# A change to a kernel

A Trainium2 kernel in raw Bass. Each change is traced through the code before it is run; then its result is given, and at the end why.

## The inputs

From the reference program:

~~~python
kernel_name = 'mk_flamingo_gated_d1_seqx_r8_d6c229'
~~~

The reference program's inputs, by name, type and shape:

~~~text
x: float32 [4, 256, 256]
ctx_2048: float32 [4, 256, 256]
g_xattn: float32 [1]
g_ffn: float32 [1]
L0_ffn_gate_w: float32 [8, 256]
L0_ffn_shared_gate_w: float32 [1, 256]
L0_ffn_wg: float32 [8, 176, 256]
L0_ffn_wu: float32 [8, 176, 256]
L0_ffn_wd: float32 [8, 256, 176]
L0_ffn_swg: float32 [704, 256]
L0_ffn_swu: float32 [704, 256]
L0_ffn_swd: float32 [256, 704]
~~~

## The kernel

This version passes the check below. Parts that the changes do not touch are left out, as marked.

~~~python
from contextlib import ExitStack
import concourse.bass as bass
from concourse import mybir
P = 128
B, S, D = 4, 256, 256
T = B * S
TILES = T // P
HALVES = 2
HT = TILES // HALVES
HN = HT * P
HB = B // HALVES
BT = S // P
KC = D // P
E, TOP = 8, 4
EI, SI = 176, 704
ROWS = E * EI + SI
FULL = ROWS // P
LAST = ROWS - FULL * P
UNITS = FULL + 1
MOE = E * EI // P
assert E * EI % P == 0
SHORT = UNITS - MOE - 1
ORDER = [*range(MOE, UNITS), *range(MOE)]
SEGMENTS = [[(e, max(e * EI - c * P, 0), min((e + 1) * EI - c * P, P)) for e in range(E)
             if e * EI < (c + 1) * P and (e + 1) * EI > c * P] for c in range(MOE)]
RING = 12
G = E + 1
GP = G + 1
GU = 2 * KC * P
WC = GU + D
GUL = KC * P
LN_EPS = 1e-5
FP8_MAX, ACT_EPS, W_EPS = 448.0, 1e-4, 1e-6
MAGIC = 2.0 ** 20
EXP_BITS = 0x7F800000
LEAST = 1.5 * 2.0 ** -6
F32, F32R = mybir.dt.float32, mybir.dt.float32r
BF16, I32 = mybir.dt.bfloat16, mybir.dt.int32
ALU = mybir.AluOpType
ACT = mybir.ActivationFunctionType
AX = mybir.AxisListType
def flamingo_gated_block(nc, xs, ctx_t, g_x, g_f, gate_t, w_full, w_last, out_t):
    rows_dram = nc.dram_tensor("rows_dram", (HALVES, G, HN), F32).ap()
    with ExitStack() as stack:
        def sb(name, shape, dt=F32):
            return stack.enter_context(nc.sbuf_tensor(name, shape, dt))
        def sem(name):
            return stack.enter_context(nc.semaphore(name))
        x = sb("x", [P, TILES, D])
        xc = sb("xc", [P, TILES, KC, P])
        xm = sb("xm", [P, TILES, KC, P], BF16)
        xq = sb("xq", [P, TILES, KC, P], BF16)
        xqt = sb("xqt", [P, B, KC, S], BF16)
        cw = sb("cw", [P, B, KC, 2, P])
        cm = sb("cm", [P, B, KC, 2, P], BF16)
        c_exp = sb("c_exp", [P, KC * 2 * P])
        cq = sb("cq", [P, B, KC, 2 * P], BF16)
        y2 = sb("y2", [P, TILES, D])
        x1 = x
        x1t = sb("x1t", [P, KC, T])
        h_hi = sb("h_hi", [P, KC, T], F32R)
        h_lo = sb("h_lo", [P, KC, T], F32R)
# ... lines 63 to 85 left out
        CB = HB * KC * 2
# ... lines 87 to 91 left out
        scl_c = sb("scl_c", [P, HALVES, CB])
# ... lines 93 to 106 left out
        rank = sb("rank", [P, HT, E])
        wsum = sb("wsum", [P, HT, 2])
        comb = sb("comb", [P, HT, G])
        comb_rows = sb("comb_rows", [G, HN])
        eye = sb("eye", [P, P])
        eye_b = sb("eye_b", [P, P], BF16)
        bank = [stack.enter_context(nc.psum_tensor(f"bank{i}", [P, HN], F32)) for i in range(8)]
        GATE = bank[0]
        UP = bank[1:3]
        OUT = bank[3:5]
        P0, P1, P2 = bank[5:8]
        BLK = (P0, P0)
        QT = (GATE, OUT[0])
        ATT = ((UP[0], UP[1]), None, (P0, P2), (P0, P2))
# ... lines 121 to 124 left out
        LOGIT = (P0, P1)
        LOGIT_T = (P2, P0)
        COMBT = (P1, P2)
# ... lines 128 to 138 left out
        factors_filled = sem("factors_filled")
        consts, ident_filled, gate_zeroed = sem("consts"), sem("ident_filled"), sem("gate_zeroed")
        tanh_done, gate_hi_done, gate_split = sem("tanh_done"), sem("gate_hi_done"), sem("gate_split")
        dve_did = sem("dve_did")
        ctx_amax, ctx_amax_t, ctx_blk = sem("ctx_amax"), sem("ctx_amax_t"), sem("ctx_blk")
        ctx_spread, ctx_scales = sem("ctx_spread"), sem("ctx_scales")
        ctx_scaled = sem("ctx_scaled")
        magic_done = sem("magic_done")
        cq_ready = [sem(f"cq_ready{b}") for b in range(B)]
        deq_parts, deq_ready = sem("deq_parts"), sem("deq_ready")
        logits_ready, logits_copied, logits_t = sem("logits_ready"), sem("logits_copied"), sem("logits_t")
        lg_ready, ex_in_ready, ex_ready = sem("lg_ready"), sem("ex_in_ready"), sem("ex_ready")
        comb_done, comb_psum, rows_ready = sem("comb_done"), sem("comb_psum"), sem("rows_ready")
        mean_ready, mean1_ready = sem("mean_ready"), sem("mean1_ready")
        var_ready, root_ready, centred = sem("var_ready"), sem("root_ready"), sem("centred")
        mul_x_ready, x_scaled = sem("mul_x_ready"), sem("x_scaled")
        xq_ready, xqt_psum, xqt_ready = sem("xq_ready"), sem("xqt_psum"), sem("xqt_ready")
# ... lines 156 to 170 left out
        def attended(b):
            return (1, 3, 4, 5)[b]
        def att_view(b, k, jj):
            return ATT1[jj][k][:, 0:D] if b == 1 else ATT[b][k][:, jj * D:(jj + 1) * D]
        def tiles(b):
            return range(BT * b, BT * (b + 1))
        def tile_slice(b):
            return slice(BT * b, BT * (b + 1))
        def qt_view(b):
            return QT[b][:].bitcast(BF16)[:, 0:KC * S].rearrange("p (k t) -> p k t", k=KC)
        def a_slot(n):
            return 2 if n == 2 * UNITS - 1 else n % 2
        def d_of(w, last, n):
            return last[:] if n == 2 * UNITS - 1 else w[:, n % 2, GU:WC]
        def d_hi(n, k):
            return d_of(w_hi, d_hi_last, n)[:, k * P:(k + 1) * P]
        def d_lo(n, k):
            return d_of(w_lo, d_lo_last, n)[:, k * P:(k + 1) * P]
        def number(h, i):
            return UNITS * h + i
        def ups(n):
            return n + 1 - (n // UNITS) - (1 if n % UNITS >= SHORT else 0)
        def mixes(n):
            return MOE * (n // UNITS) + max(0, n % UNITS - SHORT)
        block = stack.enter_context(nc.Block())
        @block.sync
        def _(sp):
            def load_x(b):
                sp.dma_start(x[:, tile_slice(b), :], xs[:, tile_slice(b), :]).then_inc(x_landed[b], 16)
            def load_w(n):
                c, slot = ORDER[n % UNITS], n % RING
                if n >= RING:
                    sp.wait_ge(d_lo_done, n - RING + 1)
                    sp.wait_ge(gu_lo_done, n - RING + 1)
                if c < FULL:
                    sp.dma_start(w_raw[:, slot, :], w_full[c]).then_inc(w_landed[slot], 16)
                else:
                    sp.dma_start(w_raw[:, slot, 0:GUL + D], w_last).then_inc(w_landed[slot], 16)
            def spread_rows(h):
                sp.wait_ge(rows_ready, h + 1)
                sp.dma_start(rows_dram[h], comb_rows[:]).then_inc(rows_stored, 16)
                sp.wait_ge(rows_stored, 16 * (h + 1))
                if h == 1:
                    sp.wait_ge(out_read, 2)
                sp.dma_start(sg_b[:], rows_dram[h, E:G, :].to_broadcast((P, HN))).then_inc(sg_landed, 16)
                for c in range(MOE):
                    if h == 1:
                        sp.wait_ge(mixed_done, c + 1)
                    for e, lo, hi in SEGMENTS[c]:
                        sp.dma_start(mix_b[lo:hi, c, :], rows_dram[h, e:e + 1, :].to_broadcast((hi - lo, HN)))\
                            .then_inc(mix_landed[c], 16)
            def transpose_xq(b):
                sp.wait_ge(xq_ready, b + 1)
                for jj, j in enumerate(tiles(b)):
                    for k in range(KC):
                        sp.dma_start(xqt[:, b, k, jj * P:(jj + 1) * P], xq[:, j, k, :], transpose=True).then_inc(xqt_landed[b - HB], 16)
            for b in range(HB):
                sp.dma_start(x[:, BT * b:BT * b + 1, :], xs[:, BT * b:BT * b + 1, :]).then_inc(x_landed[b], 16)
                sp.dma_start(cw[:, b, 0], ctx_t[:, b, 0]).then_inc(ctx_landed[b], 16)
            sp.wait_ge(gate_zeroed, 1)
            sp.dma_start(gate_raw[:, :, 0:GP], gate_t).then_inc(gate_w_landed, 16)
            sp.dma_start(g_raw[:, 0:1], g_x.to_broadcast((P, 1))).then_inc(gates_landed, 16)
            sp.dma_start(g_raw[:, 1:2], g_f.to_broadcast((P, 1))).then_inc(gates_landed, 16)
            load_w(0)
            load_w(1)
            load_x(2)
            load_x(3)
            for b in (2, 3):
                sp.dma_start(cw[:, b], ctx_t[:, b]).then_inc(ctx_landed[b], 16)
            for n in range(2, RING):
                load_w(n)
# ... lines 242 to 249 left out
            for k in range(KC):
                sp.wait_ge(fin_done, k + 1)
                sp.dma_start(out_t[k, :, 0:HN], fin[:, k, :]).then_inc(stored, 16)
            load_w(RING + UNITS + 1)
            spread_rows(1)
            for n in range(RING + UNITS + 2, 2 * UNITS):
                load_w(n)
            sp.wait_ge(fin_done, KC + 1)
            sp.dma_start(out_t[0, :, HN:T], fin[:, 0, :]).then_inc(stored, 16)
            sp.wait_ge(fin_done, KC + 2)
            sp.dma_start(out_t[1, :, HN:HN + S], fin[:, 1, 0:S]).then_inc(stored, 16)
            sp.wait_ge(stored, 16 * (HALVES * KC + 1))
        @block.gpsimd
        def _(pool):
            nc.gpsimd.memzero(gate_raw[:]).then_inc(gate_zeroed, 1)
            nc.gpsimd.memset(eye[:], 0.0).then_inc(ident_filled, 1)
            nc.gpsimd.memset(factors[:, 0, :], 1.0)
            nc.gpsimd.memset(factors[:, 1, :], (ACT_EPS / FP8_MAX) ** 2)
            nc.gpsimd.memset(halves[:, 0, :], -0.5)
            nc.gpsimd.memset(halves[:, 1, :], 0.5).then_inc(factors_filled, 1)
            pool.wait_ge(ident_filled, 1)
            nc.gpsimd.affine_select(out=eye[:], in_=eye[:], compare_op=ALU.not_equal, fill=1.0, base=0,
                                    pattern=[[-1, P]], channel_multiplier=1).then_inc(ident_filled, 1)
            nc.gpsimd.memset(earlier[:], 0.0).then_inc(ident_filled, 1)
            nc.gpsimd.memset(blk_w[:], 0.0)
            pool.wait_ge(ident_filled, 3)
            nc.gpsimd.affine_select(out=earlier[:], in_=earlier[:], compare_op=ALU.is_ge, fill=1.0, base=0,
                                    pattern=[[-1, E], [1, E]], channel_multiplier=0)
            nc.gpsimd.tensor_copy(eye_b[:], eye[:]).then_inc(consts, 1)
            def roots(b):
                pool.wait_ge(var_ready, b + 1)
                nc.gpsimd.tensor_tensor(root[:, b], ve[:, b], halves[:], ALU.pow).then_inc(root_ready, 1)
            def dequant_parts(h):
                bs = slice(HB * h, HB * (h + 1))
                pool.wait_ge(mul_x_ready, HB * (h + 1))
                nc.gpsimd.tensor_tensor(deq_x[:, bs], safe_x[:, HT * h:HT * (h + 1)].rearrange("p (b j) k -> p b j k", b=HB),
                                        root[:, bs, 0, :].unsqueeze(3).to_broadcast((P, HB, BT, KC)), ALU.mult)
                pool.wait_ge(ctx_scales, h + 1)
                pool.wait_ge(tanh_done, 1)
                nc.gpsimd.tensor_scalar(back_g[:, h, :], safe_c[:, h, :], -1.0 / FP8_MAX, g_tanh[:, 0:1], ALU.mult, ALU.mult)\
                    .then_inc(deq_parts, 1)
            def dequant_scales(h):
                by_batch = (P, HB, BT, 2)
                back = back_g[:, h, :].rearrange("p (b k n) -> p b k n", b=HB, k=KC)
                pool.wait_ge(deq_parts, h + 1)
                for k in range(KC):
                    last = nc.gpsimd.tensor_tensor(
                        deq[:, HT * h:HT * (h + 1), k, :].rearrange("p (b j) n -> p b j n", b=HB),
                        deq_x[:, HB * h:HB * (h + 1), :, k].unsqueeze(3).to_broadcast(by_batch),
                        back[:, :, k, :].unsqueeze(2).to_broadcast(by_batch), ALU.mult)
                last.then_inc(deq_ready, 1)
            def inverse_std1(b):
                pool.wait_ge(var1_ready, b + 1)
                nc.gpsimd.tensor_tensor(rstd1[:, tile_slice(b)], ve1[:, tile_slice(b)], halves[:, 0, :], ALU.pow)\
                    .then_inc(rstd1_ready, 1)
            def residual_sum_0():
                pool.wait_ge(part0_done, 1)
                pool.wait_ge(res0_ready, 1)
                for j in tiles(0):
                    nc.gpsimd.tensor_tensor(x1[:, j, :], x1[:, j, :], y2[:, j, :], ALU.add).then_inc(x1_ready[0], 1)
            def low_gu(n):
                cols = GUL if n % UNITS == SHORT else GU
                pool.wait_ge(gu_hi_done, n + 1)
                nc.gpsimd.tensor_tensor(w_lo[:, n % 2, 0:cols], w_raw[:, n % RING, 0:cols],
                                        w_hi[:, n % 2, 0:cols].bitcast(F32), ALU.subtract).then_inc(gu_lo_done, 1)
            def low_first(which):
                cols = slice(which * KC * P, (which + 1) * KC * P)
                pool.wait_ge(gu_hi_done, 1)
                nc.gpsimd.tensor_tensor(w_lo[:, 0, cols], w_raw[:, 0, cols], w_hi[:, 0, cols].bitcast(F32), ALU.subtract)\
                    .then_inc(gate_lo_done if which == 0 else gu_lo_done, 1)
            def low_d(n):
                at = GUL if n % UNITS == SHORT else GU
                pool.wait_ge(d_hi_done, n + 1)
                nc.gpsimd.tensor_tensor(d_of(w_lo, d_lo_last, n), w_raw[:, n % RING, at:at + D],
                                        d_of(w_hi, d_hi_last, n).bitcast(F32), ALU.subtract).then_inc(d_lo_done, 1)
            def low_gate_w():
                pool.wait_ge(gate_hi_done, 1)
                nc.gpsimd.tensor_tensor(gate_hl[:, :, GP:2 * GP], gate_raw[:, :, 0:GP], gate_hl[:, :, 0:GP].bitcast(F32),
                                        ALU.subtract).then_inc(gate_split, 1)
            def weights(n):
                low_gu(n + 1)
                low_d(n)
            roots(0)
            roots(1)
            dequant_parts(0)
            dequant_scales(0)
            pool.wait_ge(cq_ready[1], 1)
            low_first(0)
            residual_sum_0()
            low_gate_w()
            inverse_std1(0)
            inverse_std1(1)
            pool.wait_ge(y2_ready, 2)
            low_first(1)
            weights(0)
            weights(1)
            weights(2)
# ... lines 347 to 376 left out
        def _(a):
            for b in range(HB):
                a.dma_start(x[:, BT * b + 1:BT * (b + 1), :], xs[:, BT * b + 1:BT * (b + 1), :])\
                    .then_inc(x_second_landed[b], 16)
                a.dma_start(cw[:, b, 1], ctx_t[:, b, 1]).then_inc(ctx_landed[b], 16)
            a.preload_act_table(ACT.Silu)
            def centre(b):
                a.wait_ge(mean_ready, b + 1)
                for j in tiles(b):
                    last = nc.scalar.activation(xc[:, j].rearrange("p k c -> p (k c)"), x[:, j, :], ACT.Identity,
                                                scale=-1.0, bias=mv[:, 0, j, 0:1])
                last.then_inc(centred, 1)
            def scale_ctx(b):
                h, per = b // HB, 2 * KC
                a.wait_ge(ctx_scales, h + 1)
                for i in range(per):
                    at = (b % HB) * per + i
                    last = nc.scalar.activation(cw[:, b, i // 2, i % 2, :], cw[:, b, i // 2, i % 2, :], ACT.Copy,
                                                scale=scl_c[:, h, at:at + 1])
                last.then_inc(ctx_scaled, 1)
            def scale_x(b):
                a.wait_ge(mul_x_ready, b + 1)
                for j in tiles(b):
                    for k in range(KC):
                        last = nc.scalar.activation(xc[:, j, k, :], xc[:, j, k, :], ACT.Copy, scale=mul_x[:, j, k:k + 1])
                last.then_inc(x_scaled, 1)
            def magic_x(b):
                a.wait_ge(x_scaled, b + 1)
                nc.scalar.activation(xm[:, tile_slice(b)], xc[:, tile_slice(b)], ACT.Abs, scale=MAGIC).then_inc(magic_done, 1)
            def magic_ctx(b):
                a.wait_ge(ctx_scaled, b + 1)
                nc.scalar.activation(cm[:, b], cw[:, b], ACT.Abs, scale=MAGIC).then_inc(magic_done, 1)
            def copy_xqt(b):
                a.wait_ge(xqt_psum, b + 1)
                nc.scalar.activation(xqt[:, b], qt_view(b), ACT.Copy).then_inc(xqt_ready, 1)
            def residual0(b):
                a.wait_ge(deq_ready, b // HB + 1)
                for jj, j in enumerate(tiles(b)):
                    a.wait_ge(att_ready, attended(b) - (1 if b == 1 and jj == 0 else 0))
                    for n in range(2):
                        ns = slice(n * P, (n + 1) * P)
                        last = nc.scalar.activation(y2[:, j, ns], att_view(b, 0, jj)[:, ns], ACT.Copy, scale=deq[:, j, 0, n:n + 1])
                last.then_inc(res0_ready, 1)
            def copy_x1t(b):
                a.wait_ge(x1t_psum, KC * (b + 1))
                nc.scalar.activation(x1t[:, :, b * S:(b + 1) * S], X1T[b][:].rearrange("p (k t) -> p k t", k=KC), ACT.Copy)\
                    .then_inc(x1t_copied, 1)
            def high_h(b):
                a.wait_ge(y2t_psum, KC * (b + 1))
                nc.scalar.activation(h_hi[:, :, b * S:(b + 1) * S], Y2T[b][:].rearrange("p (k t) -> p k t", k=KC), ACT.Copy)\
                    .then_inc(h_hi_done, 1)
            def high_h_by_blocks(b):
                ts = slice(b * S, (b + 1) * S)
                for k, done in enumerate((h_hi_first, h_hi_done)):
                    a.wait_ge(y2t_psum, KC * b + k + 1)
                    nc.scalar.activation(h_hi[:, k, ts], Y2T1[k][:, 0:S], ACT.Copy).then_inc(done, 1)
            def high_gate_w():
                a.wait_ge(gate_w_landed, 16)
                nc.scalar.activation(gate_hl[:], gate_raw[:], ACT.Copy).then_inc(gate_hi_done, 1)
            def copy_logits(h):
                a.wait_ge(logits_ready, h + 1)
                nc.scalar.activation(lg_rows[:], LOGIT[h][:], ACT.Copy).then_inc(logits_copied, 1)
            def exp_router(h):
                a.wait_ge(ex_in_ready, h + 1)
                nc.scalar.activation(ex[:], ex_in[:], ACT.Exp).then_inc(ex_ready, 1)
            def copy_comb(h):
                a.wait_ge(comb_psum, h + 1)
                if h == 1:
                    a.wait_ge(rows_stored, 16)
                nc.scalar.activation(comb_rows[:], COMBT[h][0:G, :], ACT.Copy).then_inc(rows_ready, 1)
            def high_gu(n):
                cols = GUL if n % UNITS == SHORT else GU
                a.wait_ge(w_landed[n % RING], 16 * (n // RING + 1))
                if n >= 2:
                    if (n - 2) % UNITS == SHORT:
                        a.wait_ge(gate_done, n - 1)
                    else:
                        a.wait_ge(up_done, ups(n - 2))
                nc.scalar.activation(w_hi[:, n % 2, 0:cols], w_raw[:, n % RING, 0:cols], ACT.Copy).then_inc(gu_hi_done, 1)
            def high_d(n):
                at = GUL if n % UNITS == SHORT else GU
                nc.scalar.activation(d_of(w_hi, d_hi_last, n), w_raw[:, n % RING, at:at + D], ACT.Copy)\
                    .then_inc(d_hi_done, 1)
            def silu_unit(n):
                i = n % UNITS
                a.wait_ge(gate_done, n + 1)
                if i < SHORT:
                    nc.scalar.activation(silu[:, n % 2, :], GATE[:], ACT.Silu).then_inc(silu_done, 1)
                elif i == SHORT:
                    nc.scalar.activation(silu[0:LAST, n % 2, :], UP[n % 2][0:LAST, :], ACT.Silu).then_inc(silu_done, 1)
                else:
                    nc.scalar.activation(GATE[:], GATE[:], ACT.Silu).then_inc(silu_done, 1)
            def high_a(n):
                rows = LAST if n % UNITS == SHORT else P
                a.wait_ge(act_done, n + 1)
                nc.scalar.activation(a_hi[0:rows, a_slot(n), :], UP[n % 2][0:rows, :], ACT.Copy).then_inc(a_hi_done, 1)
            def front(n):
                if n + 1 < 2 * UNITS:
                    high_gu(n + 1)
            def middle(n):
                silu_unit(n)
                high_d(n)
            def unit(n):
                front(n)
                middle(n)
                high_a(n)
            centre(0)
            scale_x(0)
            centre(1)
            a.wait_ge(gates_landed, 32)
            nc.scalar.activation(g_tanh[:], g_raw[:], ACT.Tanh).then_inc(tanh_done, 1)
            magic_x(0)
            scale_ctx(0)
            scale_x(1)
            magic_x(1)
            copy_xqt(0)
            scale_ctx(1)
            magic_ctx(1)
            high_gu(0)
            copy_xqt(1)
            residual0(0)
            high_gate_w()
            residual0(1)
            high_d(0)
            high_gu(1)
            copy_x1t(0)
            copy_x1t(1)
            high_h(0)
            high_h_by_blocks(1)
            copy_logits(0)
# ... lines 507 to 593 left out
        def _(v):
            steps = [0]
            def did(ins):
                steps[0] += 1
                ins.then_inc(dve_did, 1)
                return steps[0]
            def after(step):
                v.wait_ge(dve_did, step)
            def max_ctx(b):
                v.wait_ge(ctx_landed[b], 32 if b < HB else 16)
                per = 2 * KC
                nc.vector.tensor_reduce(amax_c[:, b // HB, (b % HB) * per:(b % HB + 1) * per],
                                        cw[:, b].rearrange("p k n c -> p (k n) c"),
                                        op=ALU.max, axis=AX.X, apply_absolute_value=True).then_inc(ctx_amax, 1)
            def moments(which, src, b, done, step=None):
                if step is None:
                    for j in tiles(b):
                        last = nc.vector.bn_stats(bn[:, which, j, :], src[:, j, :])
                    step = did(last)
                after(step)
                for j in tiles(b):
                    last = nc.vector.bn_aggr(mv[:, which, j, :], bn[:, which, j, :])
                last.then_inc(done, 1)
            def sums_x(j, landed):
                v.wait_ge(landed, 16)
                return did(nc.vector.bn_stats(bn[:, 0, j, :], x[:, j, :]))
            def stats_x(b, step=None):
                if step is None:
                    v.wait_ge(x_landed[b], 16)
                moments(0, x, b, mean_ready, step)
                v.wait_ge(mean_ready, b + 1)
                nc.vector.scalar_tensor_tensor(ve[:, b], mv[:, 0, tile_slice(b), 1].unsqueeze(1).to_broadcast((P, 2, BT)), LN_EPS,
                                               factors[:], ALU.add, ALU.mult).then_inc(var_ready, 1)
            def block_max_ctx(h):
                v.wait_ge(ctx_amax_t, h + 1)
                largest = nc.vector.tensor_reduce(blk_c[:, h:h + 1], BLK[h][0:CB, 0:P], op=ALU.max, axis=AX.X)
                if h == 0:
                    largest.then_inc(ctx_blk, 1)
                    return
                after(did(largest))
                nc.vector.tensor_copy(blk_w[0:CB, :], blk_c[:, h:h + 1].to_broadcast((CB, P))).then_inc(ctx_blk, 1)
            def scales_ctx(h):
                v.wait_ge(ctx_spread, h + 1)
                safe = did(nc.vector.tensor_scalar(safe_c[:, h, :], BLK[h][:, P:P + CB], W_EPS, None, ALU.max))
                after(safe)
                after(did(nc.vector.reciprocal(scl_c[:, h, :], safe_c[:, h, :])))
                nc.vector.tensor_scalar(scl_c[:, h, :], scl_c[:, h, :], FP8_MAX, None, ALU.mult).then_inc(ctx_scales, 1)
            def flat(t):
                return t.rearrange("p a b c -> p (a b c)")
            def views_x(b):
                js = tile_slice(b)
                return flat(xc[:, js]), flat(xm[:, js]), flat(xq[:, js])
            def views_ctx(b):
                return flat(cw[:, b]), flat(cm[:, b]), cq[:, b].rearrange("p k c -> p (k c)")
            def power_of_two_ctx0():
                v.wait_ge(ctx_scaled, 1)
                val, mag, _ = views_ctx(0)
                after(did(nc.vector.tensor_scalar(c_exp[:].bitcast(I32), val.bitcast(I32), EXP_BITS, None, ALU.bitwise_and)))
                after(did(nc.vector.tensor_scalar(mag, c_exp[:], 1.5 * MAGIC, LEAST * MAGIC, ALU.mult, ALU.max)))
            def rounded(views, magics, done):
                val, mag, out = views
                v.wait_ge(magic_done, magics)
                after(did(nc.vector.scalar_tensor_tensor(val, mag, LEAST * MAGIC, val, ALU.max, ALU.add)))
                nc.vector.scalar_tensor_tensor(out, mag, LEAST * MAGIC, val, ALU.max, ALU.subtract).then_inc(done, 1)
            def max_x(b):
                v.wait_ge(centred, b + 1)
                return did(nc.vector.tensor_reduce(amax_x[:, tile_slice(b), :], xc[:, tile_slice(b)],
                                                   op=ALU.max, axis=AX.X, apply_absolute_value=True))
            def scales_x(b, amax_step):
                js = tile_slice(b)
                v.wait_ge(root_ready, b + 1)
                after(amax_step)
                after(did(nc.vector.scalar_tensor_tensor(safe_x[:, js], amax_x[:, js], 1.0 / FP8_MAX,
                                                         root[:, b, 1, :].unsqueeze(2).to_broadcast((P, BT, KC)),
                                                         ALU.mult, ALU.max)))
                nc.vector.reciprocal(mul_x[:, js], safe_x[:, js]).then_inc(mul_x_ready, 1)
            def residual1(b):
                v.wait_ge(deq_ready, b // HB + 1)
                for jj, j in enumerate(tiles(b)):
                    v.wait_ge(att_ready, attended(b) - (1 if b == 1 and jj == 0 else 0))
                    for n in range(2):
                        ns = slice(n * P, (n + 1) * P)
                        last = nc.vector.scalar_tensor_tensor(x1[:, j, ns], att_view(b, 1, jj)[:, ns],
                                                              deq[:, j, 1, n:n + 1], x[:, j, ns], ALU.mult, ALU.add)
                if b == 0:
                    last.then_inc(part0_done, 1)
                    return None
                return did(last)
            def residual_sum(b, step):
                after(step)
                v.wait_ge(res0_ready, b + 1)
                nc.vector.tensor_tensor(x1[:, tile_slice(b), :], x1[:, tile_slice(b), :], y2[:, tile_slice(b), :], ALU.add)\
                    .then_inc(x1_ready[b], 1)
            def stats_x1(b):
                if b == 0:
                    for jj, j in enumerate(tiles(0)):
                        v.wait_ge(x1_ready[0], jj + 1)
                        step = did(nc.vector.bn_stats(bn[:, 1, j, :], x1[:, j, :]))
                else:
                    v.wait_ge(x1_ready[b], 1)
                    step = None
                moments(1, x1, b, mean1_ready, step)
                v.wait_ge(mean1_ready, b + 1)
                nc.vector.tensor_scalar(ve1[:, tile_slice(b)], mv[:, 1, tile_slice(b), 1], LN_EPS, None, ALU.add)\
                    .then_inc(var1_ready, 1)
            def norm_x1(b):
                v.wait_ge(rstd1_ready, b + 1)
                for j in tiles(b):
                    last = nc.vector.tensor_scalar(y2[:, j, :], x1[:, j, :], mv[:, 1, j, 0:1], rstd1[:, j:j + 1],
                                                   ALU.subtract, ALU.mult)
                    if b == 1 and j < BT * b + 1:
                        last.then_inc(y2_first, 1)
                last.then_inc(y2_ready, 1)
            def low_h(b):
                ts = slice(b * S, (b + 1) * S)
                v.wait_ge(h_hi_done, b + 1)
                nc.vector.tensor_tensor(h_lo[:, :, ts], Y2T[b][:].rearrange("p (k t) -> p k t", k=KC),
                                        h_hi[:, :, ts].bitcast(F32), ALU.subtract).then_inc(h_lo_done, 1)
            def low_h_by_blocks(b):
                ts = slice(b * S, (b + 1) * S)
                v.wait_ge(h_hi_first, 1)
                nc.vector.tensor_tensor(h_lo[:, 0, ts], Y2T1[0][:, 0:S], h_hi[:, 0, ts].bitcast(F32), ALU.subtract)
                v.wait_ge(h_hi_done, b + 1)
                nc.vector.tensor_tensor(h_lo[:, 1, ts], Y2T1[1][:, 0:S], h_hi[:, 1, ts].bitcast(F32), ALU.subtract)\
                    .then_inc(h_lo_done, 1)
# ... lines 719 to 734 left out
            def route_rank(equal):
                after(equal)
                after(did(nc.vector.tensor_tensor(eq[:], eq[:], earlier[:].unsqueeze(1).to_broadcast((P, HT, E, E)), ALU.mult)))
                after(did(nc.vector.tensor_tensor(gt[:], gt[:], eq[:], ALU.add)))
                return did(nc.vector.tensor_reduce(rank[:], gt[:], op=ALU.add, axis=AX.X))
            def route_weigh(h, ranked):
                after(ranked)
                v.wait_ge(ex_ready, h + 1)
                if h == 1:
                    v.wait_ge(comb_psum, h)
                chosen = did(nc.vector.scalar_tensor_tensor(comb[:, :, 0:E], rank[:], TOP - 0.5, ex[:, :, 0:E], ALU.is_lt, ALU.mult))
                nc.vector.tensor_scalar(wsum[:, :, 1], ex[:, :, E], 1.0, None, ALU.add)
                after(chosen)
                after(did(nc.vector.tensor_reduce(wsum[:, :, 0:1], comb[:, :, 0:E], op=ALU.add, axis=AX.X)))
                after(did(nc.vector.reciprocal(wsum[:], wsum[:])))
                nc.vector.tensor_tensor(comb[:, :, 0:E], comb[:, :, 0:E], wsum[:, :, 0:1].to_broadcast((P, HT, E)), ALU.mult)
                nc.vector.tensor_copy(comb[:, :, E:G], wsum[:, :, 1:2]).then_inc(comb_done, 1)
            def mixed(n):
                c = ORDER[n % UNITS]
                v.wait_ge(silu_done, n + 1)
                v.wait_ge(mix_landed[c], 16 * len(SEGMENTS[c]) * (n // UNITS + 1))
                nc.vector.tensor_tensor(silu[:, n % 2, :], GATE[:], mix_b[:, c, :], ALU.mult).then_inc(mixed_done, 1)
# ... lines 757 to 768 left out
            def low_a(n):
                v.wait_ge(a_hi_done, n + 1)
                if n % UNITS == SHORT:
                    nc.vector.tensor_tensor(a_hi[LAST:2 * LAST, n % 2, :], UP[n % 2][0:LAST, :],
                                            a_hi[0:LAST, n % 2, :].bitcast(F32), ALU.subtract).then_inc(a_lo_done, 1)
                else:
                    nc.vector.tensor_tensor(a_lo[:, a_slot(n), :], UP[n % 2][:], a_hi[:, a_slot(n), :].bitcast(F32),
                                            ALU.subtract).then_inc(a_lo_done, 1)
            def acts(n):
                if n % UNITS > SHORT:
                    mixed(n)
                gated(n)
            def unit(n):
                acts(n)
                low_a(n)
            def weigh_shared(h):
                v.wait_ge(sg_landed, 16 * (h + 1))
                if h == 1:
                    v.wait_ge(stored, 16 * KC)
                for k in range(KC):
                    v.wait_ge(out_done, 2 * KC * h + k + 1)
                    nc.vector.tensor_tensor(fin[:, k, :], OUT[k][:], sg_b[:], ALU.mult).then_inc(out_read, 1)
            def add_shared(h, k):
                v.wait_ge(out_read, KC * h + k + 1)
                xt = x1t[:, k, h * HN:(h + 1) * HN]
                return did(nc.vector.scalar_tensor_tensor(xt, fin[:, k, :], g_tanh[:, 1:2], xt, ALU.mult, ALU.add))
# ... lines 795 to 806 left out
            def finish(h, added):
                for k in range(KC):
                    after(added[k])
                    v.wait_ge(out_done, 2 * KC * h + KC + k + 1)
                    nc.vector.scalar_tensor_tensor(fin[:, k, :], OUT[k][:], g_tanh[:, 1:2], x1t[:, k, h * HN:(h + 1) * HN],
                                                   ALU.mult, ALU.add).then_inc(fin_done, 1)
            sums_x(1, x_second_landed[0])
            sums_0 = sums_x(0, x_landed[0])
# ... lines 815 to 821 left out
            max_ctx(1)
            v.wait_ge(consts, 1)
            block_max_ctx(0)
            max_1 = max_x(1)
            scales_ctx(0)
            scales_x(1, max_1)
            rounded(views_x(0), 1, xq_ready)
            power_of_two_ctx0()
            rounded(views_ctx(0), 1, cq_ready[0])
            rounded(views_x(1), 2, xq_ready)
            rounded(views_ctx(1), 3, cq_ready[1])
            residual1(0)
            part_1 = residual1(1)
            stats_x1(0)
            residual_sum(1, part_1)
            stats_x1(1)
            norm_x1(0)
# ... lines 839 to 864 left out
            acts(6)
            weigh_shared(0)
            low_a(6)
            acts(7)
            low_a(7)
            acts(8)
            rounded(views_ctx(2), 4, cq_ready[2])
            low_a(8)
            acts(9)
            rounded(views_x(2), 5, xq_ready)
            low_a(9)
            acts(10)
            rounded(views_x(3), 6, xq_ready)
            low_a(10)
            acts(11)
            rounded(views_ctx(3), 7, cq_ready[3])
            low_a(11)
            acts(12)
            part_2 = residual1(2)
            low_a(12)
            residual_sum(2, part_2)
            stats_x1(2)
# ... lines 887 to 928 left out
        def _(pe):
            def ctx_block_max(h):
                pe.wait_ge(ctx_amax, HB * (h + 1))
                if h == 0:
                    pe.wait_ge(consts, 1)
                else:
                    pe.wait_ge(logits_copied, 1)
                nc.tensor.transpose(BLK[h][0:CB, 0:P], amax_c[:, h, :], eye[:]).then_inc(ctx_amax_t, 1)
            def ctx_spread_max(h):
                pe.wait_ge(ctx_blk, h + 1)
                if h == 0:
                    nc.tensor.matmul(BLK[h][:, P:P + CB], blk_c[:, h:h + 1].to_broadcast((CB, P)), eye[0:CB, 0:CB],
                                     start=True, stop=True).then_inc(ctx_spread, 1)
                else:
                    nc.tensor.matmul(BLK[h][:, P:P + CB], blk_w[:], eye[:, 0:CB], start=True, stop=True).then_inc(ctx_spread, 1)
            def transpose_xq(b):
                pe.wait_ge(xq_ready, b + 1)
                view = qt_view(b)
                for jj, j in enumerate(tiles(b)):
                    for k in range(KC):
                        last = nc.tensor.transpose(view[:, k, jj * P:(jj + 1) * P], xq[:, j, k, :], eye_b[:])
                last.then_inc(xqt_psum, 1)
            def attend(b):
                if b < HB:
                    pe.wait_ge(xqt_ready, b + 1)
                else:
                    pe.wait_ge(xqt_landed[b - HB], 16 * BT * KC)
                pe.wait_ge(cq_ready[b], 1)
                if b == 2:
                    pe.wait_ge(ctx_scales, 2)
                    pe.wait_ge(lg_ready, 1)
                if b == 3:
                    pe.wait_ge(x1_ready[2], 1)
                for k in range(KC):
                    for jj in range(BT):
                        last = nc.tensor.matmul(att_view(b, k, jj), xqt[:, b, k, jj * P:(jj + 1) * P],
                                                cq[:, b, k, :], start=True, stop=True)
                last.then_inc(att_ready, 1)
            def attend_by_tiles(b):
                pe.wait_ge(xqt_ready, b + 1)
                pe.wait_ge(cq_ready[b], 1)
                for jj in range(BT):
                    for k in range(KC):
                        last = nc.tensor.matmul(att_view(b, k, jj), xqt[:, b, k, jj * P:(jj + 1) * P],
                                                cq[:, b, k, :], start=True, stop=True)
                    last.then_inc(att_ready, 1)
            def transpose_tokens(b, src, dst, done):
                for k in range(KC):
                    for jj, j in enumerate(tiles(b)):
                        last = nc.tensor.transpose(dst[b][:, k * S + jj * P:k * S + (jj + 1) * P], src[:, j, k * P:(k + 1) * P], eye[:])
                    last.then_inc(done, 1)
            def transpose_x1(b):
                pe.wait_ge(x1_ready[b], BT if b == 0 else 1)
                transpose_tokens(b, x1, X1T, x1t_psum)
            def transpose_y2(b):
                pe.wait_ge(y2_ready, b + 1)
                if b == 2:
                    pe.wait_ge(x1t_copied, 3)
                transpose_tokens(b, y2, Y2T, y2t_psum)
            def transpose_y2_by_blocks(b):
                pe.wait_ge(y2_first, 1)
                for jj, j in enumerate(tiles(b)):
                    if jj == 1:
                        pe.wait_ge(y2_ready, b + 1)
                    for k in range(KC):
                        done = nc.tensor.transpose(Y2T1[k][:, jj * P:(jj + 1) * P], y2[:, j, k * P:(k + 1) * P], eye[:])
                        if jj == 1:
                            done.then_inc(y2t_psum, 1)
            def three_passes(out, w, x_of, start, stop):
                blocks = len(w)
                for k in range(blocks):
                    for i, (a, b) in enumerate(((0, 0), (0, 1), (1, 0))):
                        last = nc.tensor.matmul(out, w[k][a], x_of[k][b], start=(start and k == 0 and i == 0),
                                                stop=(stop and k == blocks - 1 and i == 2))
                return last
            def tokens(h):
                ts = slice(h * HN, (h + 1) * HN)
                return [(h_hi[:, k, ts], h_lo[:, k, ts]) for k in range(KC)]
            def w_gu(n, which):
                at = which * KC * P
                return [(w_hi[:, n % 2, at + k * P:at + (k + 1) * P], w_lo[:, n % 2, at + k * P:at + (k + 1) * P])
                        for k in range(KC)]
            def router(h):
                pe.wait_ge(h_hi_done, HB * (h + 1))
                pe.wait_ge(h_lo_done, HB * h + 1)
                ts = slice(h * HN, (h + 1) * HN)
                for k in range(KC):
                    nc.tensor.matmul(LOGIT[h][:], gate_hl[:, k, :], h_hi[:, k, ts], start=(k == 0), stop=False)
                pe.wait_ge(h_lo_done, HB * (h + 1))
                for k in range(KC):
                    last = nc.tensor.matmul(LOGIT[h][:], gate_hl[:, k, :], h_lo[:, k, ts], start=False, stop=(k == KC - 1))
                last.then_inc(logits_ready, 1)
# ... lines 1021 to 1040 left out
            def transpose_logits(h):
                pe.wait_ge(logits_copied, h + 1)
                if h == 1:
                    pe.wait_ge(x1t_copied, 4)
                for jj in range(HT):
                    last = nc.tensor.transpose(LOGIT_T[h][:, jj * P:(jj + 1) * P], lg_rows[:, jj * P:(jj + 1) * P], eye[:])
                last.then_inc(logits_t, 1)
            def transpose_comb(h):
                pe.wait_ge(comb_done, h + 1)
                for jj in range(HT):
                    last = nc.tensor.transpose(COMBT[h][0:G, jj * P:(jj + 1) * P], comb[:, jj, :], eye[:])
                last.then_inc(comb_psum, 1)
            def keep_clock_up(count):
                for _ in range(count):
                    nc.tensor.matmul(GATE[:], eye_b[:], xqt[:, 0].rearrange("p k t -> p (k t)"), start=True, stop=True)
# ... lines 1056 to 1069 left out
            def up(n):
                if n % UNITS == SHORT:
                    return
                if n >= 2:
                    pe.wait_ge(a_lo_done, n - 1)
                three_passes(UP[n % 2][:], w_gu(n, 1), tokens(n // UNITS), True, True).then_inc(up_done, 1)
            def down(n):
                h, i = n // UNITS, n % UNITS
                start, stop = i in (0, SHORT + 1), i in (SHORT, UNITS - 1)
                pe.wait_ge(d_lo_done, n + 1)
                if start:
                    if i == 0 and h == 1:
                        pe.wait_ge(fin_done, KC)
                    if i == SHORT + 1:
                        pe.wait_ge(out_read, KC * (h + 1))
                if i == SHORT:
                    pe.wait_ge(a_lo_done, n + 1)
                    for k in range(KC):
                        nc.tensor.matmul(OUT[k][:], d_hi(n, k), a_hi[:, a_slot(n), :], start=start, stop=False)
                        nc.tensor.matmul(OUT[k][:], d_lo(n, k), a_hi[:, a_slot(n), :], start=False, stop=stop)\
                            .then_inc(out_done, 1)
                    return
                pe.wait_ge(a_hi_done, n + 1)
                nc.tensor.matmul(OUT[0][:], d_hi(n, 0), a_hi[:, a_slot(n), :], start=start, stop=False)
                nc.tensor.matmul(OUT[0][:], d_lo(n, 0), a_hi[:, a_slot(n), :], start=False, stop=False)
                nc.tensor.matmul(OUT[1][:], d_hi(n, 1), a_hi[:, a_slot(n), :], start=start, stop=False)
                pe.wait_ge(a_lo_done, n + 1)
                done = nc.tensor.matmul(OUT[0][:], d_hi(n, 0), a_lo[:, a_slot(n), :], start=False, stop=stop)
                if stop:
                    done.then_inc(out_done, 1)
                nc.tensor.matmul(OUT[1][:], d_lo(n, 1), a_hi[:, a_slot(n), :], start=False, stop=False)
                done = nc.tensor.matmul(OUT[1][:], d_hi(n, 1), a_lo[:, a_slot(n), :], start=False, stop=stop)
                if stop:
                    done.then_inc(out_done, 1)
            def down_block(n, k, stop=False):
                pe.wait_ge(d_lo_done, n + 1)
                pe.wait_ge(a_hi_done, n + 1)
                nc.tensor.matmul(OUT[k][:], d_hi(n, k), a_hi[:, a_slot(n), :], start=False, stop=False)
                nc.tensor.matmul(OUT[k][:], d_lo(n, k), a_hi[:, a_slot(n), :], start=False, stop=False)
                pe.wait_ge(a_lo_done, n + 1)
                done = nc.tensor.matmul(OUT[k][:], d_hi(n, k), a_lo[:, a_slot(n), :], start=False, stop=stop)
                if stop:
                    done.then_inc(out_done, 1)
            def unit(n):
                gate(n)
                up(n)
                down(n - 1)
            ctx_block_max(0)
            ctx_spread_max(0)
            transpose_xq(0)
            attend(0)
            transpose_xq(1)
            keep_clock_up(2)
            attend_by_tiles(1)
            keep_clock_up(9)
            transpose_x1(0)
            keep_clock_up(4)
            transpose_x1(1)
# ... lines 1128 to 1135 left out
            transpose_logits(0)
            three_passes(UP[0][:], w[1:], tokens(0)[1:], False, True).then_inc(up_done, 1)
            unit(1)
            unit(2)
# ... lines 1140 to 1194 left out
def kernel(**inputs):
# ... lines 1196 to 1206 left out
    def cols(w, chunks, rows):
        return w.reshape(chunks, rows, KC, P).transpose(0, 3, 2, 1).reshape(chunks, P, KC * rows)
# ... lines 1209 to 1217 left out
    args = [nc.dram_tensor(n, v.shape, mybir.dt.from_np(v.dtype), kind="ExternalInput").ap() for n, v in arrays.items()]
    out_t = nc.dram_tensor("out_t", (KC, P, T), F32, kind="ExternalOutput").ap()
# ... lines 1220 to 1224 left out
~~~

## The check

Each version is built for the chip and then run in the instruction-level simulator with its race detector on. The run must end, and the outputs must be finite and agree with the reference within bounds. A version can fail by a data race, a semaphore race, a deadlock, NaN or inf, wrong values, a read of memory that it has not written, or a refusal by the build. The simulator fills memory that was never written with NaN and refuses most reads of bytes that still belong to an earlier tile. The race detector takes semaphore waits and drains, with what follows from them, as order. Queue order serves between TensorE's matmuls and transposes, except in the row-tile case below; on another engine it does not order a compute instruction's write after an earlier compute instruction's read, whatever the distance. It also counts as data races, when nothing orders them, two engines on one PSUM bank and 32-partition quadrant, reads included; two matmuls from different row tiles of one tiling mode into one bank and quadrant; and two Pool instructions in which different Q7 cores both read or both write the same 16 partitions, the cores being counted from each operand's start partition. A wait on an engine's compute instruction covers its earlier compute instructions. Most reads of SBUF or PSUM bytes last written under another tensor's name are refused, padding included.

## Change 1, to the kernel above

~~~diff
--- before.py
+++ after.py
@@ -32,7 +32,6 @@
 LN_EPS = 1e-5
 FP8_MAX, ACT_EPS, W_EPS = 448.0, 1e-4, 1e-6
 MAGIC = 2.0 ** 20
-EXP_BITS = 0x7F800000
 LEAST = 1.5 * 2.0 ** -6
 F32, F32R = mybir.dt.float32, mybir.dt.float32r
 BF16, I32 = mybir.dt.bfloat16, mybir.dt.int32
@@ -53,7 +52,6 @@
         xqt = sb("xqt", [P, B, KC, S], BF16)
         cw = sb("cw", [P, B, KC, 2, P])
         cm = sb("cm", [P, B, KC, 2, P], BF16)
-        c_exp = sb("c_exp", [P, KC * 2 * P])
         cq = sb("cq", [P, B, KC, 2 * P], BF16)
         y2 = sb("y2", [P, TILES, D])
         x1 = x
@@ -110,6 +108,7 @@
         comb_rows = sb("comb_rows", [G, HN])
         eye = sb("eye", [P, P])
         eye_b = sb("eye_b", [P, P], BF16)
+        minus_eye = sb("minus_eye", [P, P])
         bank = [stack.enter_context(nc.psum_tensor(f"bank{i}", [P, HN], F32)) for i in range(8)]
         GATE = bank[0]
         UP = bank[1:3]
@@ -143,7 +142,7 @@
         ctx_amax, ctx_amax_t, ctx_blk = sem("ctx_amax"), sem("ctx_amax_t"), sem("ctx_blk")
         ctx_spread, ctx_scales = sem("ctx_spread"), sem("ctx_scales")
         ctx_scaled = sem("ctx_scaled")
-        magic_done = sem("magic_done")
+        magic_done, clamped, x_summed = sem("magic_done"), sem("clamped"), sem("x_summed")
         cq_ready = [sem(f"cq_ready{b}") for b in range(B)]
         deq_parts, deq_ready = sem("deq_parts"), sem("deq_ready")
         logits_ready, logits_copied, logits_t = sem("logits_ready"), sem("logits_copied"), sem("logits_t")
@@ -176,8 +175,6 @@
             return range(BT * b, BT * (b + 1))
         def tile_slice(b):
             return slice(BT * b, BT * (b + 1))
-        def qt_view(b):
-            return QT[b][:].bitcast(BF16)[:, 0:KC * S].rearrange("p (k t) -> p k t", k=KC)
         def a_slot(n):
             return 2 if n == 2 * UNITS - 1 else n % 2
         def d_of(w, last, n):
@@ -275,7 +272,8 @@
             pool.wait_ge(ident_filled, 3)
             nc.gpsimd.affine_select(out=earlier[:], in_=earlier[:], compare_op=ALU.is_ge, fill=1.0, base=0,
                                     pattern=[[-1, E], [1, E]], channel_multiplier=0)
-            nc.gpsimd.tensor_copy(eye_b[:], eye[:]).then_inc(consts, 1)
+            nc.gpsimd.tensor_copy(eye_b[:], eye[:])
+            nc.gpsimd.tensor_scalar(minus_eye[:], eye[:], -1.0, None, ALU.mult).then_inc(consts, 1)
             def roots(b):
                 pool.wait_ge(var_ready, b + 1)
                 nc.gpsimd.tensor_tensor(root[:, b], ve[:, b], halves[:], ALU.pow).then_inc(root_ready, 1)
@@ -333,10 +331,9 @@
             roots(1)
             dequant_parts(0)
             dequant_scales(0)
-            pool.wait_ge(cq_ready[1], 1)
-            low_first(0)
             residual_sum_0()
             low_gate_w()
+            low_first(0)
             inverse_std1(0)
             inverse_std1(1)
             pool.wait_ge(y2_ready, 2)
@@ -408,7 +405,7 @@
                 nc.scalar.activation(cm[:, b], cw[:, b], ACT.Abs, scale=MAGIC).then_inc(magic_done, 1)
             def copy_xqt(b):
                 a.wait_ge(xqt_psum, b + 1)
-                nc.scalar.activation(xqt[:, b], qt_view(b), ACT.Copy).then_inc(xqt_ready, 1)
+                nc.scalar.activation(xqt[:, b], QT[b][:].rearrange("p (k t) -> p k t", k=KC), ACT.Copy).then_inc(xqt_ready, 1)
             def residual0(b):
                 a.wait_ge(deq_ready, b // HB + 1)
                 for jj, j in enumerate(tiles(b)):
@@ -487,16 +484,16 @@
             nc.scalar.activation(g_tanh[:], g_raw[:], ACT.Tanh).then_inc(tanh_done, 1)
             magic_x(0)
             scale_ctx(0)
+            magic_ctx(0)
             scale_x(1)
             magic_x(1)
             copy_xqt(0)
-            scale_ctx(1)
             magic_ctx(1)
-            high_gu(0)
+            residual0(0)
             copy_xqt(1)
-            residual0(0)
             high_gate_w()
             residual0(1)
+            high_gu(0)
             high_d(0)
             high_gu(1)
             copy_x1t(0)
@@ -645,16 +642,24 @@
                 return flat(xc[:, js]), flat(xm[:, js]), flat(xq[:, js])
             def views_ctx(b):
                 return flat(cw[:, b]), flat(cm[:, b]), cq[:, b].rearrange("p k c -> p (k c)")
-            def power_of_two_ctx0():
-                v.wait_ge(ctx_scaled, 1)
-                val, mag, _ = views_ctx(0)
-                after(did(nc.vector.tensor_scalar(c_exp[:].bitcast(I32), val.bitcast(I32), EXP_BITS, None, ALU.bitwise_and)))
-                after(did(nc.vector.tensor_scalar(mag, c_exp[:], 1.5 * MAGIC, LEAST * MAGIC, ALU.mult, ALU.max)))
             def rounded(views, magics, done):
                 val, mag, out = views
                 v.wait_ge(magic_done, magics)
                 after(did(nc.vector.scalar_tensor_tensor(val, mag, LEAST * MAGIC, val, ALU.max, ALU.add)))
                 nc.vector.scalar_tensor_tensor(out, mag, LEAST * MAGIC, val, ALU.max, ALU.subtract).then_inc(done, 1)
+            def sum_with_magic_x(b, magics):
+                val, mag, _ = views_x(b)
+                v.wait_ge(magic_done, magics)
+                least = nc.vector.tensor_scalar(mag, mag, LEAST * MAGIC, None, ALU.max)
+                least.then_inc(clamped, 1)
+                v.wait_ge(clamped, b + 1)
+                nc.vector.tensor_tensor(val, val, mag, ALU.add).then_inc(x_summed, 1)
+            def scale_ctx1():
+                v.wait_ge(ctx_scales, 1)
+                for i in range(2 * KC):
+                    last = nc.vector.tensor_scalar(cw[:, 1, i // 2, i % 2, :], cw[:, 1, i // 2, i % 2, :],
+                                                   scl_c[:, 0, 2 * KC + i:2 * KC + i + 1], None, ALU.mult)
+                last.then_inc(ctx_scaled, 1)
             def max_x(b):
                 v.wait_ge(centred, b + 1)
                 return did(nc.vector.tensor_reduce(amax_x[:, tile_slice(b), :], xc[:, tile_slice(b)],
@@ -825,11 +830,11 @@
             max_1 = max_x(1)
             scales_ctx(0)
             scales_x(1, max_1)
-            rounded(views_x(0), 1, xq_ready)
-            power_of_two_ctx0()
-            rounded(views_ctx(0), 1, cq_ready[0])
-            rounded(views_x(1), 2, xq_ready)
-            rounded(views_ctx(1), 3, cq_ready[1])
+            sum_with_magic_x(0, 1)
+            scale_ctx1()
+            rounded(views_ctx(0), 2, cq_ready[0])
+            sum_with_magic_x(1, 3)
+            rounded(views_ctx(1), 4, cq_ready[1])
             residual1(0)
             part_1 = residual1(1)
             stats_x1(0)
@@ -868,16 +873,16 @@
             acts(7)
             low_a(7)
             acts(8)
-            rounded(views_ctx(2), 4, cq_ready[2])
+            rounded(views_ctx(2), 5, cq_ready[2])
             low_a(8)
             acts(9)
-            rounded(views_x(2), 5, xq_ready)
+            rounded(views_x(2), 6, xq_ready)
             low_a(9)
             acts(10)
-            rounded(views_x(3), 6, xq_ready)
+            rounded(views_x(3), 7, xq_ready)
             low_a(10)
             acts(11)
-            rounded(views_ctx(3), 7, cq_ready[3])
+            rounded(views_ctx(3), 8, cq_ready[3])
             low_a(11)
             acts(12)
             part_2 = residual1(2)
@@ -941,12 +946,14 @@
                                      start=True, stop=True).then_inc(ctx_spread, 1)
                 else:
                     nc.tensor.matmul(BLK[h][:, P:P + CB], blk_w[:], eye[:, 0:CB], start=True, stop=True).then_inc(ctx_spread, 1)
-            def transpose_xq(b):
-                pe.wait_ge(xq_ready, b + 1)
-                view = qt_view(b)
+            def transpose_less_sums(b):
+                pe.wait_ge(clamped, b + 1)
+                pe.wait_ge(x_summed, b + 1)
                 for jj, j in enumerate(tiles(b)):
                     for k in range(KC):
-                        last = nc.tensor.transpose(view[:, k, jj * P:(jj + 1) * P], xq[:, j, k, :], eye_b[:])
+                        out = QT[b][:, k * S + jj * P:k * S + (jj + 1) * P]
+                        nc.tensor.matmul(out, xc[:, j, k, :], minus_eye[:], start=True, stop=False)
+                        last = nc.tensor.matmul(out, xm[:, j, k, :], eye_b[:], start=False, stop=True)
                 last.then_inc(xqt_psum, 1)
             def attend(b):
                 if b < HB:
@@ -1116,9 +1123,9 @@
                 down(n - 1)
             ctx_block_max(0)
             ctx_spread_max(0)
-            transpose_xq(0)
+            transpose_less_sums(0)
             attend(0)
-            transpose_xq(1)
+            transpose_less_sums(1)
             keep_clock_up(2)
             attend_by_tiles(1)
             keep_clock_up(9)
~~~

### Trace

1. The diff, in order.
   - `EXP_BITS` and `c_exp` go, and `minus_eye` [128,128] fp32 comes.
   - Semaphores `clamped` and `x_summed` are added, and `qt_view` goes.
   - Pool: a `tensor_scalar` fills `minus_eye` before `consts`. `low_first(0)` moves after `low_gate_w()` and loses its `cq_ready[1]` wait.
   - ACT: `copy_xqt` reads QT as fp32. `magic_ctx(0)` is added, `scale_ctx(1)` is removed, and `residual0(0)` and `high_gu(0)` move.
   - DVE: `power_of_two_ctx0` goes. `sum_with_magic_x` (xm, xc) and `scale_ctx1` (cw[:,1], `ctx_scaled`) come. Magic counts rise by one.
   - PE: `transpose_less_sums` writes banks 0 and 3 from xc and xm.

2. Space and the new constant. `c_exp` frees 2048 bytes per partition and `minus_eye` takes 512, so the total shrinks. Pool writes `minus_eye` from `eye` after `pool.wait_ge(ident_filled, 3)`, which covers the `affine_select` on `eye`. `consts` now rides on this last instruction and covers the earlier `eye_b` copy. PE passes `pe.wait_ge(consts, 1)` in `ctx_block_max(0)` before it reads either one.

3. Is the new PE group legal and correct? `xc[:, j, k, :]` and `minus_eye` are both fp32, while `xm[:, j, k, :]` and `eye_b` are both bf16. Output is fp32 [128,128], at columns k*256 + jj*128: 0, 256, 128, 384. Each slice opens with start=True and closes before the next begins. The Trainium skill says that `first_mm` clears the bank's written bits but not its data, so finished slices stay. The result is -(val+mag)+mag, the transpose of the old `mag - val` with the same clamp LEAST*MAGIC = 24576, exact in bf16. The bank holds 512 fp32, and `copy_xqt` reads all 512. The values hold.

4. Order inside `sum_with_magic_x(b, magics)`. The clamp on `mag` waits for ACT's `magic_done`, so both ACT's write of xm and its read of xc are over. The sum waits `clamped >= b+1`. PE waits on both `clamped` and `x_summed` at b+1. Only DVE increments them, once per b, and the second pair follows the first on DVE with waits on its own clamp. These close.

5. Magic counts. ACT order is magic_x(0)=1, magic_ctx(0)=2, magic_x(1)=3, magic_ctx(1)=4. DVE waits 1, 2, 3, 4 for x0, ctx0, x1, ctx1. The later waits 5, 6, 7, 8 replace 4, 5, 6, 7, which fits one extra increment. ACT alone produces it in the printed lines.

6. `scale_ctx1` indices and hazards. Scales are columns 4+i for i=0..3, which matches `at = (b % HB) * per + i` for b=1; CB is 8. It writes cw[:,1], which `max_ctx(1)` read on DVE. That read increments `ctx_amax`, PE waits for 2, and the chain through `ctx_spread` and the `ctx_scales` wait orders the write. No data race there.

7. Who increments `ctx_scaled` now? ACT `scale_ctx(0)` ends with `last.then_inc(ctx_scaled, 1)`, and DVE `scale_ctx1` ends with `last.then_inc(ctx_scaled, 1)`. ACT then runs `magic_ctx(0)`, whose wait is `a.wait_ge(ctx_scaled, b + 1)`, that is, >= 1. Can DVE's increment meet it?
   - ACT: magic_x(0) makes `magic_done` 1, then come the four activations of `scale_ctx(0)`, then the wait.
   - DVE: `sum_with_magic_x(0, 1)` needs `magic_done >= 1`, and then `scale_ctx1` waits only `ctx_scales >= 1`, which DVE itself posted earlier.
   - Neither wait depends on `scale_ctx(0)` having finished, nor on `magic_ctx(0)` having passed its wait.

   So value 1 may come from either engine. If DVE's arrives first, `magic_ctx(0)` reads cw[:,0] while the last activation of `scale_ctx(0)` may be unfinished. Even with ACT first in time, the DVE increment is unordered with the wait. In the old printed order both `scale_ctx` calls were ACT's, so one queue produced 1 and then 2. For `magic_ctx(1)`, waiting for 2, both increments are needed and that wait is sound. The fault is the wait for 1: a semaphore race.

8. `xq_ready` after the change. Old increments were x0, x1, x2, x3, which gives 1..4. Now x0 and x1 go through `x_summed`; only `rounded(views_x(2), 6, xq_ready)` and `rounded(views_x(3), 7, xq_ready)` are left, so the count ends at 2 in the printed lines. SP's helper still has `sp.wait_ge(xq_ready, b + 1)` and increments `xqt_landed[b - HB]`. PE's `attend(2)` waits `xqt_landed[0]` for 16*2*2 = 64. The helper's calls are in left-out lines; but the b - HB index and PE's waits call for b = 2 and 3, with waits of 3 and 4. Value 3 never arrives, so SP stops, and with it the later loads, stores and PE. This hang comes in the second half, around unit 9, long after step 7.

9. Moved Pool and ACT work. `low_first(0)` still has `pool.wait_ge(gu_hi_done, 1)`, so the dropped `cq_ready[1]` wait was only pacing. ACT's `high_gu(0)` follows `residual0(1)`, which needs `deq_ready` 1 and `att_ready` up to 3. PE reaches those after `copy_xqt(1)`, which ACT issues earlier. `residual0(0)` before `copy_xqt(1)` needs `att_ready` 1, posted by `attend(0)` ahead of `transpose_less_sums(1)`. No cycle.

10. Bank neighbours. `transpose_less_sums(1)` writes bank 3 (OUT[0]); ACT reads it only after `xqt_psum` 2. `keep_clock_up` writes bank 0 after `attend(0)` has waited `xqt_ready` 1, so ACT's read of bank 0 is over. Both close.

11. Weighing. Two faults remain: the ambiguous wait `ctx_scaled >= 1` near the start, and the missing `xq_ready` counts that stop the second half. The first is met far earlier in the run, and it does not depend on the actual timing, since no wait orders the DVE increment against ACT's wait. The forecast is a semaphore race, with the deadlock behind it as the alternative.

Verdict before the run: it fails with a semaphore race (chance of passing: 2 in 100).

### Result

The version failed with a semaphore race.

~~~text
SemaphoreRace: Activation (I-442) waits for semaphore $153 ctx_scaled >= 1, which can be met by Activation (I-440) (incremented it to 1) and also by DVE (I-879) (incremented it to 2): on hardware the wait may pass after either.
~~~

## Trying a fix

Step 7 found this fault: `ctx_scaled` >= 1 in `magic_ctx(0)` can be met by I-440, Activation's increment from `scale_ctx(0)`, or by I-879, the DVE increment from `scale_ctx1`. The DVE increment needs ordering after Activation's. Step 8's missing `xq_ready` counts need mending too.

~~~diff
--- before.py
+++ after.py
@@ -218,5 +218,5 @@
                             .then_inc(mix_landed[c], 16)
             def transpose_xq(b):
-                sp.wait_ge(xq_ready, b + 1)
+                sp.wait_ge(xq_ready, b - HB + 1)
                 for jj, j in enumerate(tiles(b)):
                     for k in range(KC):
@@ -658,4 +658,6 @@
                 v.wait_ge(ctx_scales, 1)
                 for i in range(2 * KC):
+                    if i == 2 * KC - 1:
+                        v.wait_ge(ctx_scaled, 1)
                     last = nc.vector.tensor_scalar(cw[:, 1, i // 2, i % 2, :], cw[:, 1, i // 2, i % 2, :],
                                                    scl_c[:, 0, 2 * KC + i:2 * KC + i + 1], None, ALU.mult)
~~~

The DVE increment now follows Activation's first one, so only `scale_ctx(0)` can supply value 1; `magic_ctx(1)` still needs 2, and later counts stay as they were. `scale_ctx(0)` needs nothing that DVE does after this wait, so no cycle forms. SP now waits for `xq_ready` 1 and 2, exactly what batches 2 and 3 supply. The remaining risk is an unprinted wait on `xq_ready`, or a bank or value fault that the first stop hid. Chance of passing: 82 in 100.

The patched version passed the check.

The run confirms that the check is met with both hunks in; the patched version was not run on a chip. The patch cures the semaphore race. It adds one order: the last of the four products in `scale_ctx1` waits for `scale_ctx(0)`, though `rounded(views_ctx(0), 2, cq_ready[0])` waits for later ACT work anyway. The `xq_ready` hunk was not tested alone; which batches the helper serves rests on left-out calls.

## Why change 1 failed

The deciding rule is in the message: a wait is ambiguous when unordered increments can each meet it. An increment that the wait did not count, but that can meet it in place of a counted one, is safe only when it is ordered after the wait or after the increments that the wait counted; the new DVE increment was ordered after neither. Before the change both scalings were ACT instructions on one queue, so 1 could mean only batch 0.

A chip is exposed too (not run). If DVE finishes first, `magic_ctx(0)` may read cw[:, 0] before the last scaling has landed. The Trainium skill, in its VectorE page, measures stale same-engine reads without a semaphore, mainly on VectorE and for one ScalarE operand. That this ACT pair would go stale is possible, not measured.

The trace in hindsight. The forecast was right, and step 7 decided it. One place is false. Step 8 says "This hang comes in the second half, around unit 9". ROWS is 8*176 + 704 = 2112, FULL is 16 and UNITS is 17, so unit 9 lies in the first half, numbers 0 to 16; only the data belongs to batches 2 and 3.

Step 8's second fault stands in the printed code: waits of 3 and 4 against a count that ends at 2. It rested partly on the left-out calls of SP's helper. The patched version does not have it, because it waits `b - HB + 1`, that is, 1 and 2. The hang itself was not run.

To carry over. When one of several producers of a counting semaphore moves to another engine, check for each wait whether the other producer's increment can supply the awaited value. When a producer stops incrementing a counter, recount every remaining wait on it.
